# A change to a kernel

A Trainium2 kernel in Tile. Each change is traced through the code before it is run; then its result is given, and at the end why.

## The kernel

This version passes the check below. Parts that the changes do not touch are left out, as marked.

~~~python
from contextlib import ExitStack, contextmanager
import numpy as np
import concourse.bass as bass
import concourse.tile as tile
from concourse import mybir
from concourse._compat import with_exitstack
F32 = mybir.dt.float32
F16 = mybir.dt.float16
BF16 = mybir.dt.bfloat16
I32 = mybir.dt.int32
AF = mybir.ActivationFunctionType
ALU = mybir.AluOpType
AX = mybir.AxisListType
P = 128
D = 128
LN_EPS = 1e-5
BN_EPS = 1e-5
G = 8
W = 152
AHEAD = 3
BEHIND = 1
CB = 4
KG = 65
UE = 256
UT = UE // P
UG = P * G // UE
WC = 256
WOVER = 32
QB = 7
class Plan:
    def __init__(self, n_nodes: int, n_edges: int):
        self.n_nodes, self.n_edges = n_nodes, n_edges
        self.windows, u = [], 0
        while u < UG * KG:
            n = 1
            while u + n < UG * KG and self.reach(u * UE, (u + n + 1) * UE) <= WC:
                n += 1
            self.windows.append((u, n))
            u += n
    def reach(self, a: int, b: int) -> float:
        nodes = self.n_nodes * ((b / self.n_edges) ** 2 - (a / self.n_edges) ** 2)
        return nodes * (1 + 4 / (b - a) ** 0.5) + 2
    def below(self, e: int) -> int:
        q = e / self.n_edges
        return int(self.n_nodes * (q * q - 8 * q * (q * (1 - q) / self.n_edges) ** 0.5)) - 1
    def above(self, e: int) -> int:
        q = e / self.n_edges
        return int(self.n_nodes * (q * q + 8 * q * (q * (1 - q) / self.n_edges) ** 0.5)) + 2
    def unit(self, u: int) -> int:
        return min(WOVER, int(2 * np.ceil(self.reach(u * UE, (u + 1) * UE) / 2)))
    def group(self, s: int) -> int:
        b = min((s + 1) * P * G, self.n_edges)
        return min(W, int(8 * np.ceil(self.reach(s * P * G, b) / 8)))
def runs(widths):
    first = 0
    for i in range(1, len(widths) + 1):
        if i == len(widths) or widths[i] != widths[first]:
            yield first, i - first, widths[first]
            first = i
@with_exitstack
def gnn_kernel(ctx: ExitStack, tc: tile.TileContext, t: dict, out: bass.AP):
    nc = tc.nc
    x, src, dst, edge_attr = t["x"], t["src"], t["dst"], t["edge_attr_128"]
    N, E = x.shape[0], src.shape[0]
    NB = -(-N // P)
    NF = N // P
    assert N % P and E % G == 0
    GE = P * G
    NGF = E // GE
    RP = (E - NGF * GE) // G
    assert RP > 0
    NG = NGF + 1
    assert NG <= P and KG < NGF
    NCH = -(-NB // CB)
    NX = N // P
    LX = max(q for q in range(1, 7) if NX % q == 0)
    NW = -(-N // W)
    NU, NUA = KG * UG, NG * UG
    NT = KG * G
    NQ = -(-NB // QB)
    assert NB == NQ * QB
    plan = Plan(N, E)
    windows = plan.windows
    window_of = {u: c for c, (a, n) in enumerate(windows) for u in range(a, a + n)}
    pairs = [min(2, len(windows) - c) for c in range(0, len(windows), 2)]
    CODES = NB * max(plan.unit(u) for u in range(NU))
    MID = CODES // 2
    const = ctx.enter_context(tc.tile_pool(name="const", bufs=1))
    big = ctx.enter_context(tc.tile_pool(name="big", bufs=1))
    dram = ctx.enter_context(tc.tile_pool(name="dram", bufs=1, space=bass.MemoryType.DRAM))
    ps_e = ctx.enter_context(tc.tile_pool(name="ps_e", bufs=2, space=bass.MemoryType.PSUM))
    ps_c = ctx.enter_context(tc.tile_pool(name="ps_c", bufs=1, space=bass.MemoryType.PSUM))
    psum = ctx.enter_context(ExitStack())
    ps_a = psum.enter_context(tc.tile_pool(name="ps_a", bufs=3, space=bass.MemoryType.PSUM))
    ps_n = psum.enter_context(tc.tile_pool(name="ps_n", bufs=1, space=bass.MemoryType.PSUM))
    small = ctx.enter_context(tc.tile_pool(name="small", bufs=3))
    work = ctx.enter_context(tc.tile_pool(name="work", bufs=3))
    edge = ctx.enter_context(tc.tile_pool(name="edge", bufs=3))
    acc = big.tile([P, N + WC], F32)
    srcs = big.tile([P, NG * G], I32)
    dloc = big.tile([P, NG, G], F32)
    slo = big.tile([P, NT], F32)
    code = big.tile([P, NT], F32)
    brow = const.tile([1, NG], I32)
    hrow = const.tile([1, len(windows)], I32)
    urow = const.tile([1, NU], I32)
    wrow = const.tile([1, NG], I32)
    total = const.tile([1, 1], I32)
    tables = [dram.tile([N, D], F32, name=f"table{i}") for i in range(4)]
    resid = dram.tile([N, D], F32, name="resid")
    counts = [dram.tile([P, NQ, n, QB, WC], F16, name=f"counts{c}") for c, n in enumerate(pairs)]
    def chunks():
        for c in range(NCH):
            b0 = c * CB
            n0 = b0 * P
            yield c, b0, n0, min(CB * P, N - n0)
    def rows_io(eng, view, tl, b0, w, store):
        n0, nb = b0 * P, w // P
        pairs = []
        if nb:
            pairs.append((view[n0 : n0 + nb * P].rearrange("(b p) d -> p b d", p=P), tl[:, :nb, :]))
        if w % P:
            pairs.append((view[n0 + nb * P : n0 + w], tl[: w % P, nb, :]))
        for d, s in pairs:
            eng.dma_start(d, s) if store else eng.dma_start(s, d)
    def load_nodes(view, b0, w):
        xs = work.tile([P, CB, D], F32, name="xs", bufs=4)
        if w % P:
            nc.vector.memset(xs[:, w // P, :], 0.0)
        rows_io(nc.sync, view, xs, b0, w, False)
        return xs
    def by_group(pool, v, name):
        a = pool.tile([NG, GE], I32, name=name)
        m = NGF // 32 * 32
        nc.vector.memset(a[m:], -1)
        nc.sync.dma_start(a[:m], v[: m * GE].rearrange("(g e) -> g e", e=GE))
        nc.sync.dma_start(a[m:NGF], v[m * GE : NGF * GE].rearrange("(g e) -> g e", e=GE))
        nc.sync.dma_start(a[NGF:, : E - NGF * GE], v[NGF * GE :].rearrange("(o e) -> o e", o=1))
        return a
    depth = [0]
    @contextmanager
    def in_order(*more_engines):
        with ExitStack() as stack:
            if not depth[0]:
                stack.enter_context(tc.manual_schedule(engines={
                    mybir.EngineType.DVE, mybir.EngineType.PE, mybir.EngineType.Activation,
                    *more_engines}))
            depth[0] += 1
            yield
            depth[0] -= 1
# ... lines 151 to 153 left out
    pre = first.enter_context(tc.tile_pool(name="prep", bufs=1))
    def first_rows(v):
        return (v[: P * NX].rearrange("(p b) d -> p b d", p=P),
                v[P * NX :].rearrange("(p b) d -> p b d", b=1))
    x_rows, x_over = first_rows(x)
    table_rows, table_over = first_rows(tables[0])
    x_first = pre.tile([P, NX, D], F32)
    x_last = pre.tile([N - P * NX, 1, D], F32)
# ... lines 162 to 168 left out
    chunk_ends = [n0 + w for _, _, n0, w in chunks()]
    def reached(end, places, edges):
        return next((at for at in places if plan.below(at * edges) >= end), None)
    gine_ends = {e: reached(e, range(1, NG), GE) for e in chunk_ends}
# ... lines 173 to 175 left out
    diff = const.tile([P, P], I32)
    nc.gpsimd.iota(diff, pattern=[[1, P]], base=0, channel_multiplier=-1)
    ident = const.tile([P, P], F32)
    nc.vector.tensor_scalar(ident, diff, 0.0, None, op0=ALU.is_equal)
    ident16 = const.tile([P, P], F16)
    nc.vector.tensor_copy(ident16, ident)
    ident_b = const.tile([P, P], BF16)
    nc.vector.tensor_copy(ident_b, ident)
    iota = const.tile([P, W], F32)
    nc.gpsimd.iota(iota, pattern=[[1, W]], base=0, channel_multiplier=0,
                   allow_small_or_imprecise_dtypes=True)
    numbers = ps_c.tile([P, 2 * 512], F32)
    cols = numbers[:, 2 * 512 - W :]
    nc.vector.tensor_copy(cols, iota)
    more = const.tile([P, NW], F32)
    nc.gpsimd.iota(more, pattern=[[W, NW]], base=W, channel_multiplier=0,
                   allow_small_or_imprecise_dtypes=True)
    ones = const.tile([1, P], F32)
    nc.vector.memset(ones, 1.0)
    eps_ln = const.tile([P, 1], F32)
    nc.vector.memset(eps_ln, LN_EPS)
    eps_bn = const.tile([P, 1], F32)
    nc.vector.memset(eps_bn, BN_EPS)
    nc.vector.memset(acc[:, N:], 0.0)
    def bank_a():
        return ps_a.tile([P, 512], F32, name="pa")
    def bank_e():
        return ps_e.tile([P, 512], F32, name="pe")
    def bank_n():
        return ps_n.tile([P, 512], F32, name="pn")
    def norm(xs, store):
        n, nb = xs.shape[0], xs.shape[1]
        st = small.tile([P, 6, 6], F32, name="st")
        mv = small.tile([P, 6, 2], F32, name="mv")
        for j in range(nb):
            nc.vector.bn_stats(st[:n, j, :], xs[:, j, :])
        for j in range(nb):
            nc.vector.bn_aggr(mv[:n, j, :], st[:n, j, :])
        rs = small.tile([P, 2, 6], F32, name="rs")
        nc.scalar.activation(rs[:n, 0, :nb], mv[:n, :nb, 1], AF.Sqrt, bias=eps_ln[:n], scale=1.0)
        def finish():
            nc.vector.reciprocal(rs[:n, 0, :nb], rs[:n, 0, :nb])
            nc.vector.scalar_tensor_tensor(rs[:n, 1, :nb], mv[:n, :nb, 0], -1.0, rs[:n, 0, :nb],
                                           op0=ALU.mult, op1=ALU.mult)
            for j in range(nb):
                bias, scale = rs[:n, 1, j : j + 1], rs[:n, 0, j : j + 1]
                if j < (nb + 1) // 2:
                    nc.scalar.activation(xs[:, j, :], xs[:, j, :], AF.Relu, bias=bias, scale=scale)
                else:
                    nc.gpsimd.tensor_scalar(xs[:, j, :], xs[:, j, :], scale, bias, op0=ALU.mult,
                                            op1=ALU.add)
            if nb > 1:
                late = xs[:, (nb + 1) // 2 :]
                nc.gpsimd.tensor_scalar_max(late, late, 0.0)
            store()
        return finish
    def product(bank, w_t, rhs, w):
        p = bank()
        nc.tensor.matmul(p[:, :w], w_t, rhs, start=True, stop=True)
        return p[:, :w]
    def rows_of(bank, z, w):
        pt = bank().rearrange("p (b d) -> p b d", d=D)
        for j in range(-(-w // P)):
            n = min(P, w - j * P)
            nc.tensor.transpose(pt[:n, j, :], z[:, j * P : j * P + n], ident)
        return pt
    def parts_of(w):
        if w // P:
            yield P, slice(0, w // P)
        if w % P:
            yield w % P, slice(w // P, w // P + 1)
    def staged(*stages, over=None):
        with in_order():
            steps = Steps(stages)
            for chunk in list(chunks()) if over is None else over:
                steps.begin(chunk)
                steps.step()
            steps.end()
    class Steps:
        def __init__(self, stages):
            self.stages, self.under_way = stages, []
        def begin(self, chunk):
            self.under_way.append([chunk, 0, None])
        def step(self):
            for at in reversed(self.under_way):
                at[2] = self.stages[at[1]](*at[0], at[2])
                at[1] += 1
            self.under_way = [at for at in self.under_way if at[1] < len(self.stages)]
        def end(self):
            while self.under_way:
                self.step()
    cols16 = numbers[:, : 2 * 512 - W].bitcast(F16)
    assert CODES <= cols16.shape[-1]
    row = const.tile([P, 1], F32)
    nc.gpsimd.iota(row, pattern=[[0, 1]], base=-MID, channel_multiplier=1,
                   allow_small_or_imprecise_dtypes=True)
    for b in range(0, CODES, P):
        n = min(P, CODES + CODES % 2 - b)
        blk = small.tile([P, P], F16, name="blk")
        nc.vector.tensor_scalar(blk, ident, 0.0, float(b), op0=ALU.mult, op1=ALU.add)
        nc.vector.tensor_scalar(blk, blk, row, None, op0=ALU.add)
        nc.tensor.transpose(cols16[:, b : b + n], blk[:n], ident16[:n, :n])
    def transposed(f, j, step, n):
        p_t = bank_a()
        v = f[:n, j : j + (P - 1) * step + 1 : step]
        nc.tensor.transpose(p_t[:, :n], v, ident[:n, :n])
        return p_t[:, :n]
    sg = pre.tile([NG, GE], F32)
    nc.vector.tensor_copy(sg, si)
    for j in range(G):
        nc.vector.tensor_scalar_max(srcs_g[:, :, j], transposed(sg, j, G, NG), 0.0)
    def norm_first(b, got):
        if b < NX:
            xs, to = x_first[:, b : b + LX], table_rows[:, b : b + LX]
        else:
            xs, to = x_last[:], table_over
        return norm(xs, lambda: nc.sync.dma_start(to, xs))
    staged(norm_first, lambda b, finish: finish(), over=[(b,) for b in range(0, NX + 1, LX)])
    with tc.tile_pool(name="prep2", bufs=1) as pre2:
        dg = pre.tile([NG, GE], F32)
        nc.vector.tensor_copy(dg, di)
        high = pre2.tile([NG, GE], F32)
        nc.vector.tensor_scalar(high, dg, 0.0, 1.0e6, op0=ALU.is_lt, op1=ALU.mult)
        nc.vector.tensor_add(high, high, dg)
        ends = pre2.tile([NG, 3 + 2 * UG], F32)
# ... lines 301 to 305 left out
        steps = pre2.tile([NG, GE - 1], F32)
        nc.vector.tensor_tensor(steps, high[:, 1:], high[:, : GE - 1], ALU.subtract)
        nc.vector.tensor_reduce(ends[:, 2:3], steps, AX.X, ALU.min)
        span = pre2.tile([NG, 1], F32)
        nc.vector.tensor_tensor(span, ends[:, 1:2], ends[:, 0:1], ALU.subtract)
        reach = pre2.tile([NG, NW], F32)
        extra = pre2.tile([NG, 1], F32)
        nc.vector.tensor_scalar(reach, more[:NG, :], span, None, op0=ALU.is_le, op1=ALU.add,
                                accum_out=extra)
        def in_rows(cols, name):
            p_r = bank_e()
            for i, col in enumerate(cols):
                nc.tensor.matmul(p_r[:1, i * NG : (i + 1) * NG], col, ident[:NG, :NG],
                                 start=True, stop=True)
            r = pre2.tile([1, len(cols), NG], F32, name=name)
            nc.vector.tensor_copy(r.rearrange("o c g -> o (c g)"), p_r[:1, : len(cols) * NG])
            return r
# ... lines 323 to 325 left out
        lo_u = pre2.tile([1, NUA], F32)
        nc.vector.tensor_copy(lo_u.rearrange("o (g h) -> o g h", h=UG), lo_r.rearrange("o h g -> o g h"))
        hi_u = pre2.tile([1, NUA], F32)
# ... lines 329 to 332 left out
        room = pre2.tile([1, NUA], F32)
        diff_r = pre2.tile([1, NUA], F32)
        bad = pre2.tile([1, 7], F32)
        def worst(i, n):
            nc.vector.tensor_reduce(bad[:, i : i + 1], diff_r[:, :n], AX.X, ALU.max)
# ... lines 338 to 347 left out
        first_u = pre2.tile([1, NU], F32)
# ... lines 349 to 364 left out
        for i, (u, end) in enumerate(early):
# ... lines 366 to 370 left out
        some = pre2.tile([1, 1], F32)
        nc.vector.tensor_reduce(some, bad, AX.X, ALU.max)
        nc.vector.tensor_scalar(total, some, 0.0, None, op0=ALU.is_ge)
        nc.vector.tensor_tensor(diff_r[:, :NU], lo_u[:, :NU], first_u, ALU.subtract)
        nc.vector.tensor_scalar(urow, diff_r[:, :NU], float(WC - 1), 0.0, op0=ALU.min, op1=ALU.max)
        def spread(r, n):
            p_b = bank_e()
            nc.tensor.matmul(p_b[:, :n], ones, r, start=True, stop=True)
            return p_b[:, :n]
        base_all = pre2.tile([P, NG], F32)
# ... lines 381 to 383 left out
        def by_tile(f, name):
            v = pre2.tile([P, KG, G], F32, name=name)
            for j in range(G):
                nc.vector.tensor_copy(v[:, :, j], transposed(f, j * P, 1, KG))
            return v
        s_t = by_tile(sg, "s_t").rearrange("p g j -> p (g j)")
        d_t = by_tile(dg, "d_t")
        block_i = pre2.tile([P, NT], I32)
        nc.vector.tensor_copy(block_i, s_t)
        nc.vector.tensor_scalar(block_i, block_i, 7, None, op0=ALU.arith_shift_right)
        block = pre2.tile([P, NT], F32)
# ... lines 395 to 407 left out
    vrows = const.tile([12, D], F32)
    at, r = {}, 0
# ... lines 410 to 413 left out
        at[name] = r
# ... lines 415 to 417 left out
    vcols = const.tile([P, 12], F32)
    nc.vector.tensor_copy(vcols, p_v[:, :12])
    def vec(name, layer=0):
        return vcols[:, at[name] + layer : at[name] + layer + 1]
    w0 = {}
    for name in ("L0_gnn_W1", "L0_gnn_W2"):
        w0[name] = const.tile([D, 2, D], F32, name=name)
        nc.sync.dma_start(w0[name], t[name].rearrange("l i o -> i l o"))
    w1 = {}
    for name in ("w1a", "w1b", "w2a", "w2b"):
        raw = small.tile([D, D], F32, name="wraw")
# ... lines 429 to 431 left out
        w1[name] = const.tile([D, D], F32, name=name)
        nc.vector.tensor_copy(w1[name], p_w[:, :D])
    own = {}
    for name in ("eps1", "eps2"):
        e = t["L1_gnn_" + name]
        own[name] = const.tile([P, 1], F32, name=name)
        nc.sync.dma_start(own[name], bass.AP(tensor=e.tensor, offset=e.offset, ap=[[0, P], [1, 1]]))
        nc.vector.tensor_scalar_add(own[name], own[name], 1.0)
    setup.close()
    full = edge_attr[: NGF * GE].rearrange("(g p j) d -> g p (j d)", p=P, j=G)
    rest = edge_attr[NGF * GE :].rearrange("(p j) d -> p (j d)", j=G)
    def load_rows(pool, g, n):
        rows = pool.tile([P, G, D], F32, name="rows", bufs=AHEAD + 2)
        to = rows.rearrange("p g d -> p (g d)")
        if n < P:
            nc.sync.dma_start(to[:n], rest)
        elif isinstance(g, int):
            nc.sync.dma_start(to, full[g])
        else:
            nc.sync.dma_start(to, full[bass.ds(g, 1)].rearrange("o p f -> (o p) f"))
        return rows
    def gather(table, n, idx):
        g = edge.tile([P, G, D], F32, name="g", bufs=8)
        for j in range(G):
            nc.gpsimd.indirect_dma_start(
                out=g[:n, j, :], out_offset=None, in_=table,
                in_offset=bass.IndirectOffsetOnAxis(ap=idx[:n, j : j + 1], axis=0))
        return g
    def places(dl, w):
        onehot = edge.tile([P, G, W], F32, name="onehot")[:, :, :w]
        nc.vector.tensor_tensor(onehot, cols[:, None, :w].to_broadcast([P, G, w]),
                                dl[:, :, None].to_broadcast([P, G, w]), ALU.is_equal)
        return onehot
    def sums(g, n, onehot, rows):
        if rows is not None:
            nc.vector.tensor_add(g[:n], g[:n], rows[:n])
            nc.scalar.activation(g[:n], g[:n], AF.Relu)
        pe = bank_e()[:, : onehot.shape[-1]]
        for j in range(G):
            nc.tensor.matmul(pe, g[:n, j, :], onehot[:n, j, :], start=j == 0, stop=j == G - 1)
        return pe
    class Places:
        def __init__(self, row, most):
            self.row, self.most, self.got = row, most, {}
        def ready(self, s):
            if s not in self.got:
                e = min(s + 8, self.row.shape[-1])
                _, got = nc.values_load_multi_w_load_instructions(
                    self.row[0:1, s:e], engines=[mybir.EngineType.DVE], min_val=0, max_val=self.most)
                self.got = dict(zip(range(s, e), got))
        def at(self, s, w):
            self.ready(s)
            return bass.ds(self.got[s], w)
    class Columns(Places):
        def __init__(self, bases):
            super().__init__(bases, N)
            self.late = []
        def add(self, s, sums):
            a = acc[:, self.at(s, sums.shape[-1])]
            nc.vector.tensor_add(a, a, sums)
        def later(self, s, sums, behind):
            self.late.append((s, sums))
            while len(self.late) > behind:
                self.add(*self.late.pop(0))
    class Counter:
        def __init__(self, pool, zero):
            self.pool, self.zero = pool, zero
            self.at = Places(urow, WC - 1)
            self.wins, self.late, self.chores = {}, [], []
            for c in range(2):
                self.clear(c)
            while self.chores:
                self.chores.pop(0)()
        def clear(self, c):
            if c < len(windows):
                win = self.wins[c] = self.pool.tile([P, NB, WC + WOVER], F16, name="win", bufs=2)
                flat = win.rearrange("p b w -> p (b w)").bitcast(F32)
                n = flat.shape[-1] // NQ
                for q in range(NQ):
                    self.chores.append(lambda v=flat[:, q * n : (q + 1) * n], n=n: nc.scalar.copy(
                        v, self.zero.to_broadcast([P, n])))
        def store(self, c):
            to = counts[c // 2][:, :, c % 2]
            v = self.wins[c].rearrange("p (q b) w -> p q b w", b=QB)[:, :, :, :WC]
            for q in range(NQ):
                self.chores.append(lambda q=q: nc.sync.dma_start(to[:, q], v[:, q]))
        def flush(self):
            while self.late:
                u, b, n, w, pa = self.late.pop(0)
                v = self.wins[window_of[u]][:, b : b + n, self.at.at(u, w)]
                nc.vector.tensor_add(v, v, pa[:, : n * w].rearrange("p (b w) -> p b w", w=w))
        def count(self, u):
            w = plan.unit(u)
            width = NB * w
            los, ats = [], []
            for j in range(UT):
                col = u * UT + j
                lo_j = self.pool.tile([P, P], F16, name="lo_j", bufs=2 * UT)
                nc.vector.tensor_scalar(lo_j, cols16[:, MID : MID + P], slo[:, col : col + 1], None,
                                        op0=ALU.is_equal)
                at_j = self.pool.tile([P, CODES], F16, name="at_j", bufs=2 * UT)
                nc.vector.tensor_scalar(at_j[:, :width], cols16[:, :width], code[:, col : col + 1],
                                        None, op0=ALU.is_equal)
                los.append(lo_j)
                ats.append(at_j)
            self.at.ready(max(u - 1, 0))
            self.flush()
            most = 512 // w
            per = -(-NB // -(-NB // most))
            for b in range(0, NB, per):
                n = min(per, NB - b)
                pa = bank_a()
                for j in range(UT):
                    nc.tensor.matmul(pa[:, : n * w], los[j], ats[j][:, b * w : (b + n) * w],
                                     start=j == 0, stop=j == UT - 1)
                self.late.append((u, b, n, w, pa))
            c = window_of[u]
            a, n = windows[c]
            if u == a and c:
                self.store(c - 1)
            if u == a + n // 2 and c:
                self.clear(c + 1)
            for _ in range(2 if u + 1 < a + n else len(self.chores)):
                if self.chores:
                    self.chores.pop(0)()
        def end(self):
            self.flush()
            self.store(len(windows) - 1)
            while self.chores:
                self.chores.pop(0)()
    def begin(table):
        for c, b0, n0, w in chunks():
            h = load_nodes(table, b0, w)
            pt = bank_a()
            for j in range(-(-w // P)):
                nc.tensor.transpose(pt[:, j * P : (j + 1) * P], h[:, j, :], ident)
            nc.scalar.copy(acc[:, n0 : n0 + w], pt[:, :w])
    def split(table, xp):
        def high(c, b0, n0, w, got):
            h = load_nodes(table, b0, w)
            b = slice(b0, b0 - (-w // P))
            nc.scalar.copy(xp[0][:, b], h[:, : -(-w // P)])
            return h[:, : -(-w // P)], b
        def middle(c, b0, n0, w, got):
            h, b = got
            nc.vector.tensor_tensor(h, h, xp[0][:, b], ALU.subtract)
            nc.scalar.copy(xp[1][:, b], h)
            return got
        def low(c, b0, n0, w, got):
            h, b = got
            nc.vector.tensor_tensor(xp[2][:, b], h, xp[1][:, b], ALU.subtract)
        staged(high, middle, low)
    def begin_of_parts(c, b0, n0, w, xp, scale):
        pt = bank_e()
        for j in range(-(-w // P)):
            for i in range(3):
                nc.tensor.matmul(pt[:, j * P : (j + 1) * P], xp[i][:, b0 + j, :], ident_b,
                                 start=i == 0, stop=i == 2)
        nc.scalar.activation(acc[:, n0 : n0 + w], pt[:, :w], AF.Copy, scale=scale)
    def gine_edges(pool, l, counter, nodes):
        table = tables[l]
        with in_order():
            if l == 0:
                begin(table)
            rows = {}
            steps, rest = Steps(nodes), list(chunks())
            cs = Columns(brow)
            half = min((a for a, _ in windows), key=lambda a: abs(2 * a - NU))
            first, last = (0, half) if l == 0 else (half, NU)
            u = first
            for s in range(NG):
                n = P if s < NGF else RP
                for r in range(s if s else 0, min(s + AHEAD + 1, NG)):
                    if r not in rows:
                        rows[r] = load_rows(pool, r, P if r < NGF else RP)
                g = gather(table, n, srcs[:, s * G : (s + 1) * G])
                onehot = places(dloc[:, s, :], plan.group(s))
                while u < last and (u - first) * (NG - 2) < (s + 1) * (last - first):
                    counter.count(u)
                    u += 1
                cs.ready(max(s - BEHIND, 0))
                cs.later(s, sums(g, n, onehot, rows.pop(s)), BEHIND)
                rows[s] = None
                steps.step()
                ready = gine_ends[rest[0][2] + rest[0][3]]
                if ready is not None and ready <= s + 1 - BEHIND:
                    steps.begin(rest.pop(0))
            counter.flush()
            while cs.late:
                cs.add(*cs.late.pop(0))
            for chunk in rest:
                steps.begin(chunk)
                steps.step()
            steps.end()
            if l:
                counter.end()
        anew(table, None, pool, nodes)
    def gin_edges(pool, l, nodes):
        table = tables[2 + l]
        xp = [pool.tile([P, NB, D], BF16, name=f"xp{i}") for i in range(3)]
        split(table, xp)
        with in_order():
            steps, rest = Steps(nodes), list(chunks())
            cs, ch = Columns(brow), Columns(hrow)
            pieces = [(c, q) for c in range(len(pairs)) for q in range(NQ)]
            own_terms = list(chunks()) if l == 0 else []
            done = 0
            def begin_nodes(s):
                c = done // NQ
                u = windows[2 * c][0] if c < len(pairs) else NU
                for chunk in list(rest):
                    end = chunk[2] + chunk[3]
                    counted, gathered = counted_ends[end], gine_ends[end]
                    by_counts = counted is not None and u >= counted
                    by_groups = gathered is not None and s >= gathered and (
                        u == NU or chunk[2] >= gathered_from)
# ... lines 648 to 652 left out
            def piece(c, q):
                nonlocal pa
                n = pairs[c]
                piece_t = pool.tile([P, QB * 2 * WC], F16, name="piece", bufs=5)
                flat = piece_t[:, : n * QB * WC]
                nc.sync.dma_start(flat, counts[c][:, q].rearrange("p n b w -> p (n b w)"))
                v = flat.rearrange("p (n b w) -> p n b w", b=QB, w=WC)
                if q == 0:
                    pa = bank_a()[:, : n * WC].rearrange("p (n w) -> p n w", w=WC)
                if q == NQ - 1:
                    ch.ready(2 * c)
                for b in range(QB):
                    for i in range(3):
                        nc.tensor.matmul(pa, xp[i][:, q * QB + b, :], v[:, :, b, :],
                                         start=q + b + i == 0,
                                         stop=q == NQ - 1 and b == QB - 1 and i == 2)
                if q == NQ - 1:
                    for k in range(n):
                        ch.add(2 * c + k, pa[:, k, :])
            def pieces_to(n):
                nonlocal done
                while done < min(n, len(pieces)):
                    piece(*pieces[done])
                    done += 1
                    for _ in range(5):
                        if own_terms:
                            begin_of_parts(*own_terms.pop(0), xp, own[f"eps{l + 1}"])
            for s in range(KG, NG):
                n = P if s < NGF else RP
                g = gather(table, n, srcs[:, s * G : (s + 1) * G])
                onehot = places(dloc[:, s, :], plan.group(s))
                pieces_to(max(3, -(-(s - KG + 1) * len(pieces) // (NG - KG - 1))))
                cs.ready(max(s - BEHIND, KG))
                cs.later(s, sums(g, n, onehot, None), BEHIND)
                steps.step()
                begin_nodes(s + 1 - BEHIND)
            while cs.late:
                cs.add(*cs.late.pop(0))
            for chunk in rest:
                steps.begin(chunk)
                steps.step()
            steps.end()
        anew(table, own[f"eps{l + 1}"], None, nodes)
    def anew(table, scale, pool, nodes):
        def own_term(rows, n, n0):
            h = work.tile([P, CB, D], F32, name="xs", bufs=4)
            nc.sync.dma_start(h[:n, 0, :], rows)
            pt = bank_a()
            nc.tensor.transpose(pt[:, :n], h[:n, 0, :], ident[:n, :n])
            to = acc[:, n0 : n0 + n] if isinstance(n0, int) else acc[:, bass.ds(n0, n)]
            nc.scalar.activation(to, pt[:, :n], AF.Copy, scale=1.0 if scale is None else scale)
        def of_windows(g, n):
            col = g * G
            idx = small.tile([P, G], I32, name="idx")
            dl = small.tile([P, G], F32, name="dl")
            if isinstance(g, int):
                nc.vector.tensor_copy(idx, srcs[:, col : col + G])
                nc.vector.tensor_scalar_add(dl, dloc[:, g, :], float(W))
                at_g = slice(g, g + 1)
            else:
                nc.vector.tensor_copy(idx, srcs[:, bass.ds(col, G)])
                nc.vector.tensor_scalar_add(
                    dl, dloc.rearrange("p g j -> p (g j)")[:, bass.ds(col, G)], float(W))
                at_g = bass.ds(g, 1)
            k = nc.values_load(wrow[0:1, at_g], min_val=1, max_val=NW)
            b = nc.values_load(brow[0:1, at_g], engines=[mybir.EngineType.DVE],
                               min_val=0, max_val=N)
            with tc.For_i(0, k) as i:
                nc.vector.tensor_scalar_add(dl, dl, -float(W))
                g_t = gather(table, n, idx)
                pe = sums(g_t, n, places(dl, W), load_rows(pool, g, n) if pool is not None else None)
                at_c = nc.s_assert_within(b + i * W, min_val=0, max_val=N)
                a = acc[:, bass.ds(at_c, W)]
                nc.vector.tensor_add(a, a, pe)
        with tc.If(nc.values_load(total[0:1, 0:1], min_val=0, max_val=1) > 0):
            with tc.For_i(0, NF) as b:
                own_term(table[bass.ds(b * P, P), :], P, b * P)
            own_term(table[NF * P :, :], N - NF * P, NF * P)
            with tc.For_i(0, NGF) as g:
                of_windows(g, P)
            of_windows(NGF, RP)
            staged(*nodes)
    def batch_norm(l):
        st = small.tile([P, NCH, 6], F32, name="bst")
        def first(c, b0, n0, w, got):
            p = product(bank_n, w0["L0_gnn_W1"][:, l, :], acc[:, n0 : n0 + w], w)
            nc.vector.bn_stats(st[:, c, :], p)
            nc.scalar.copy(acc[:, n0 : n0 + w], p)
        def end():
            mv = small.tile([P, 2], F32, name="bmv")
            nc.vector.bn_aggr(mv, st.rearrange("p c s -> p (c s)"))
            bn = small.tile([P, 5], F32, name="bn")
            nc.scalar.activation(bn[:, 0:1], mv[:, 1:2], AF.Sqrt, bias=eps_bn, scale=1.0)
            nc.vector.reciprocal(bn[:, 1:2], bn[:, 0:1])
            nc.vector.tensor_mul(bn[:, 2:3], bn[:, 1:2], vec("L0_gnn_gamma", l))
            nc.vector.tensor_add(bn[:, 3:4], mv[:, 0:1], vec("L0_gnn_b1", l))
            nc.vector.tensor_tensor(bn[:, 3:4], vec("L0_gnn_b1", l), bn[:, 3:4], ALU.subtract)
            nc.vector.tensor_mul(bn[:, 4:5], bn[:, 3:4], bn[:, 2:3])
            nc.vector.tensor_add(bn[:, 4:5], bn[:, 4:5], vec("L0_gnn_beta", l))
            return bn[:, 2:3], bn[:, 4:5]
        return (first,), end
    def store_rows(table, pt, b0, w):
        h = work.tile([P, CB, D], F32, name="h")
        for n, b in parts_of(w):
            nc.vector.tensor_copy(h[:n, b, :], pt[:n, b, :])
        rows_io(nc.sync, table, h, b0, w, True)
    def add_rows(xs, pt, w):
        for n, b in parts_of(w):
            nc.vector.tensor_add(xs[:n, b, :], xs[:n, b, :], pt[:n, b, :])
    def gine_nodes(l, scale, bias):
        def scaled(c, b0, n0, w, got):
            y = work.tile([P, CB * P], F32, name="y", bufs=2)
            nc.scalar.activation(y[:, :w], acc[:, n0 : n0 + w], AF.Relu, bias=bias, scale=scale)
            return y
        def second(c, b0, n0, w, y):
            p = product(bank_e, w0["L0_gnn_W2"][:, l, :], y[:, :w], w)
            z = acc[:, n0 : n0 + w] if l == 0 else work.tile([P, CB * P], F32, name="z", bufs=2)[:, :w]
            nc.scalar.activation(z, p, AF.Relu, bias=vec("L0_gnn_b2", l))
            return z
        def rows(c, b0, n0, w, z):
            return rows_of(bank_a, z, w)
        def residual(c, b0, n0, w, pt):
            xs = load_nodes(x, b0, w)
            add_rows(xs, pt, w)
            rows_io(nc.sync, resid, xs, b0, w, True)
            return norm(xs[:, : -(-w // P)],
                        lambda: rows_io(nc.sync, tables[2], xs, b0, w, True))
        if l == 0:
            staged(scaled, second, rows,
                   lambda c, b0, n0, w, pt: store_rows(tables[1], pt, b0, w))
        else:
            staged(scaled, second, rows, residual, lambda c, b0, n0, w, finish: finish())
    with tc.tile_pool(name="gine", bufs=1) as gine:
        zero = gine.tile([P, 1], F32)
        nc.vector.memset(zero, 0.0)
        counter = Counter(gine, zero)
        for l in range(2):
            stages, end = batch_norm(l)
            gine_edges(gine, l, counter, stages)
            gine_nodes(l, *end())
    psum.close()
    ps_a = psum.enter_context(tc.tile_pool(name="ps_p", bufs=2, space=bass.MemoryType.PSUM))
    ps_n = psum.enter_context(tc.tile_pool(name="ps_m", bufs=2, space=bass.MemoryType.PSUM))
    def gin_nodes(l):
        k = str(l + 1)
        def hidden(c, b0, n0, w, got):
            p = product(bank_n, w1[f"w{k}a"], acc[:, n0 : n0 + w], w)
            y = work.tile([P, CB * P], F32, name="y", bufs=2)
            nc.scalar.activation(y[:, :w], p, AF.Relu, bias=vec(f"L1_gnn_b{k}a"))
            return y
        def second(c, b0, n0, w, y):
            p = product(bank_n, w1[f"w{k}b"], y[:, :w], w)
            z = work.tile([P, CB * P], F32, name="z", bufs=2)[:, :w]
            nc.scalar.activation(z, p, AF.Identity if l else AF.Relu, bias=vec(f"L1_gnn_b{k}b"))
            if l == 0:
                nc.scalar.activation(acc[:, n0 : n0 + w], z, AF.Copy, scale=own["eps2"])
            return z
        def table_3(c, b0, n0, w, z):
            store_rows(tables[3], rows_of(bank_n, z, w), b0, w)
        def result(c, b0, n0, w, z):
            xs = load_nodes(resid, b0, w)
            add_rows(xs, rows_of(bank_n, z, w), w)
            rows_io(nc.sync, out, xs, b0, w, True)
        return hidden, second, (result if l else table_3)
    with tc.tile_pool(name="gin", bufs=1) as gin:
        for l in range(2):
            gin_edges(gin, l, gin_nodes(l))
_INS = ["x", "src", "dst", "edge_attr_128",
        "L0_gnn_W1", "L0_gnn_b1", "L0_gnn_gamma", "L0_gnn_beta", "L0_gnn_W2", "L0_gnn_b2",
        "L1_gnn_w1a", "L1_gnn_b1a", "L1_gnn_w1b", "L1_gnn_b1b", "L1_gnn_eps1",
        "L1_gnn_w2a", "L1_gnn_b2a", "L1_gnn_w2b", "L1_gnn_b2b", "L1_gnn_eps2"]
def kernel(**inputs):
    import concourse.bacc as bacc
    from concourse.bass_utils import run_bass_kernel_spmd
    nc = bacc.Bacc("TRN2", target_bir_lowering=False, num_devices=1)
    arrays, args = {}, {}
    for name in _INS:
        a = np.asarray(inputs[name])
        a = np.ascontiguousarray(a.reshape(1) if a.ndim == 0 else a)
        arrays[f"in_{name}"] = a
        args[name] = nc.dram_tensor(f"in_{name}", a.shape, mybir.dt.from_np(a.dtype),
                                    kind="ExternalInput").ap()
    out = nc.dram_tensor("out", arrays["in_x"].shape, F32, kind="ExternalOutput").ap()
# ... lines 836 to 840 left out
~~~

## The check

Each version is built for the chip and then run in the instruction-level simulator with its race detector on. The run must end, and the outputs must be finite and agree with the reference within bounds. A version can fail by a data race, a semaphore race, a deadlock, NaN or inf, wrong values, a read of memory that it has not written, or a refusal by the build. The simulator fills memory that was never written with NaN and refuses most reads of bytes that still belong to an earlier tile. Tile gives a tile its slot at its first write; tiles of one tag take their slots in the order in which the code first writes them, while other ready work may be reordered; a deadlock over slots is found when the kernel is built.

## Change 1, to the kernel above

~~~diff
--- before.py
+++ after.py
@@ -20,12 +20,12 @@
 AHEAD = 3
 BEHIND = 1
 CB = 4
-KG = 65
+KG = 70
 UE = 256
 UT = UE // P
 UG = P * G // UE
 WC = 256
-WOVER = 32
+WOVER = 30
 QB = 7
 class Plan:
     def __init__(self, n_nodes: int, n_edges: int):
@@ -95,7 +95,6 @@
     ps_n = psum.enter_context(tc.tile_pool(name="ps_n", bufs=1, space=bass.MemoryType.PSUM))
     small = ctx.enter_context(tc.tile_pool(name="small", bufs=3))
     work = ctx.enter_context(tc.tile_pool(name="work", bufs=3))
-    edge = ctx.enter_context(tc.tile_pool(name="edge", bufs=3))
     acc = big.tile([P, N + WC], F32)
     srcs = big.tile([P, NG * G], I32)
     dloc = big.tile([P, NG, G], F32)
@@ -106,7 +105,8 @@
     urow = const.tile([1, NU], I32)
     wrow = const.tile([1, NG], I32)
     total = const.tile([1, 1], I32)
-    tables = [dram.tile([N, D], F32, name=f"table{i}") for i in range(4)]
+    tables = [dram.tile([N, D], F32, name=f"table{i}") for i in range(3)]
+    tables.append(dram.tile([N, 3 * D], BF16, name="table3"))
     resid = dram.tile([N, D], F32, name="resid")
     counts = [dram.tile([P, NQ, n, QB, WC], F16, name=f"counts{c}") for c, n in enumerate(pairs)]
     def chunks():
@@ -123,8 +123,8 @@
             pairs.append((view[n0 + nb * P : n0 + w], tl[: w % P, nb, :]))
         for d, s in pairs:
             eng.dma_start(d, s) if store else eng.dma_start(s, d)
-    def load_nodes(view, b0, w):
-        xs = work.tile([P, CB, D], F32, name="xs", bufs=4)
+    def load_nodes(pool, view, b0, w):
+        xs = pool.tile([P, CB, D], F32, name="xs", bufs=4 if pool is work else 8)
         if w % P:
             nc.vector.memset(xs[:, w // P, :], 0.0)
         rows_io(nc.sync, view, xs, b0, w, False)
@@ -450,15 +450,21 @@
         else:
             nc.sync.dma_start(to, full[bass.ds(g, 1)].rearrange("o p f -> (o p) f"))
         return rows
-    def gather(table, n, idx):
-        g = edge.tile([P, G, D], F32, name="g", bufs=8)
+    def in_parts(table):
+        return table.shape[-1] == 3 * D
+    def gather(pool, table, n, idx):
+        if in_parts(table):
+            g = pool.tile([P, G, 3 * D], BF16, name="g", bufs=5)
+        else:
+            g = pool.tile([P, G, D], F32, name="g", bufs=8 if pool is edge else 6)
         for j in range(G):
             nc.gpsimd.indirect_dma_start(
                 out=g[:n, j, :], out_offset=None, in_=table,
                 in_offset=bass.IndirectOffsetOnAxis(ap=idx[:n, j : j + 1], axis=0))
         return g
-    def places(dl, w):
-        onehot = edge.tile([P, G, W], F32, name="onehot")[:, :, :w]
+    def places(pool, table, dl, w):
+        onehot = pool.tile([P, G, W], BF16 if in_parts(table) else F32, name="onehot",
+                           bufs=3)[:, :, :w]
         nc.vector.tensor_tensor(onehot, cols[:, None, :w].to_broadcast([P, G, w]),
                                 dl[:, :, None].to_broadcast([P, G, w]), ALU.is_equal)
         return onehot
@@ -467,8 +473,10 @@
             nc.vector.tensor_add(g[:n], g[:n], rows[:n])
             nc.scalar.activation(g[:n], g[:n], AF.Relu)
         pe = bank_e()[:, : onehot.shape[-1]]
-        for j in range(G):
-            nc.tensor.matmul(pe, g[:n, j, :], onehot[:n, j, :], start=j == 0, stop=j == G - 1)
+        terms = [(j, f) for j in range(G) for f in range(0, g.shape[-1], D)]
+        for j, f in terms:
+            nc.tensor.matmul(pe, g[:n, j, f : f + D], onehot[:n, j, :], start=(j, f) == terms[0],
+                             stop=(j, f) == terms[-1])
         return pe
     class Places:
         def __init__(self, row, most):
@@ -561,33 +569,39 @@
                 self.chores.pop(0)()
     def begin(table):
         for c, b0, n0, w in chunks():
-            h = load_nodes(table, b0, w)
+            h = load_nodes(work, table, b0, w)
             pt = bank_a()
             for j in range(-(-w // P)):
                 nc.tensor.transpose(pt[:, j * P : (j + 1) * P], h[:, j, :], ident)
             nc.scalar.copy(acc[:, n0 : n0 + w], pt[:, :w])
     def split(table, xp):
+        def part(b, i):
+            return xp[:, b, i * D : (i + 1) * D]
         def high(c, b0, n0, w, got):
-            h = load_nodes(table, b0, w)
+            h = load_nodes(work, table, b0, w)[:, : -(-w // P)]
             b = slice(b0, b0 - (-w // P))
-            nc.scalar.copy(xp[0][:, b], h[:, : -(-w // P)])
-            return h[:, : -(-w // P)], b
+            nc.scalar.copy(part(b, 0), h)
+            return h, b
         def middle(c, b0, n0, w, got):
             h, b = got
-            nc.vector.tensor_tensor(h, h, xp[0][:, b], ALU.subtract)
-            nc.scalar.copy(xp[1][:, b], h)
+            nc.vector.tensor_tensor(h, h, part(b, 0), ALU.subtract)
+            nc.scalar.copy(part(b, 1), h)
             return got
         def low(c, b0, n0, w, got):
             h, b = got
-            nc.vector.tensor_tensor(xp[2][:, b], h, xp[1][:, b], ALU.subtract)
+            nc.vector.tensor_tensor(part(b, 2), h, part(b, 1), ALU.subtract)
         staged(high, middle, low)
-    def begin_of_parts(c, b0, n0, w, xp, scale):
+    def load_parts(table, xp):
+        nc.vector.memset(xp[:, NB - 1], 0.0)
+        for c, b0, n0, w in chunks():
+            rows_io(nc.sync, table, xp[:, b0 : b0 - (-w // P)], b0, w, False)
+    def of_parts(xp, b, nb, scale, to):
         pt = bank_e()
-        for j in range(-(-w // P)):
+        for j in range(nb):
             for i in range(3):
-                nc.tensor.matmul(pt[:, j * P : (j + 1) * P], xp[i][:, b0 + j, :], ident_b,
-                                 start=i == 0, stop=i == 2)
-        nc.scalar.activation(acc[:, n0 : n0 + w], pt[:, :w], AF.Copy, scale=scale)
+                nc.tensor.matmul(pt[:, j * P : (j + 1) * P], xp[:, b + j, i * D : (i + 1) * D],
+                                 ident_b, start=i == 0, stop=i == 2)
+        nc.scalar.activation(to, pt[:, : to.shape[-1]], AF.Copy, scale=scale)
     def gine_edges(pool, l, counter, nodes):
         table = tables[l]
         with in_order():
@@ -604,8 +618,8 @@
                 for r in range(s if s else 0, min(s + AHEAD + 1, NG)):
                     if r not in rows:
                         rows[r] = load_rows(pool, r, P if r < NGF else RP)
-                g = gather(table, n, srcs[:, s * G : (s + 1) * G])
-                onehot = places(dloc[:, s, :], plan.group(s))
+                g = gather(edge, table, n, srcs[:, s * G : (s + 1) * G])
+                onehot = places(edge, table, dloc[:, s, :], plan.group(s))
                 while u < last and (u - first) * (NG - 2) < (s + 1) * (last - first):
                     counter.count(u)
                     u += 1
@@ -625,11 +639,11 @@
             steps.end()
             if l:
                 counter.end()
-        anew(table, None, pool, nodes)
+        anew(edge, table, None, pool, nodes)
     def gin_edges(pool, l, nodes):
         table = tables[2 + l]
-        xp = [pool.tile([P, NB, D], BF16, name=f"xp{i}") for i in range(3)]
-        split(table, xp)
+        xp = pool.tile([P, NB, 3 * D], BF16, name="xp")
+        (load_parts if in_parts(table) else split)(table, xp)
         with in_order():
             steps, rest = Steps(nodes), list(chunks())
             cs, ch = Columns(brow), Columns(hrow)
@@ -663,7 +677,7 @@
                     ch.ready(2 * c)
                 for b in range(QB):
                     for i in range(3):
-                        nc.tensor.matmul(pa, xp[i][:, q * QB + b, :], v[:, :, b, :],
+                        nc.tensor.matmul(pa, xp[:, q * QB + b, i * D : (i + 1) * D], v[:, :, b, :],
                                          start=q + b + i == 0,
                                          stop=q == NQ - 1 and b == QB - 1 and i == 2)
                 if q == NQ - 1:
@@ -676,11 +690,12 @@
                     done += 1
                     for _ in range(5):
                         if own_terms:
-                            begin_of_parts(*own_terms.pop(0), xp, own[f"eps{l + 1}"])
+                            _, b0, n0, w = own_terms.pop(0)
+                            of_parts(xp, b0, -(-w // P), own[f"eps{l + 1}"], acc[:, n0 : n0 + w])
             for s in range(KG, NG):
                 n = P if s < NGF else RP
-                g = gather(table, n, srcs[:, s * G : (s + 1) * G])
-                onehot = places(dloc[:, s, :], plan.group(s))
+                g = gather(pool, table, n, srcs[:, s * G : (s + 1) * G])
+                onehot = places(pool, table, dloc[:, s, :], plan.group(s))
                 pieces_to(max(3, -(-(s - KG + 1) * len(pieces) // (NG - KG - 1))))
                 cs.ready(max(s - BEHIND, KG))
                 cs.later(s, sums(g, n, onehot, None), BEHIND)
@@ -692,14 +707,20 @@
                 steps.begin(chunk)
                 steps.step()
             steps.end()
-        anew(table, own[f"eps{l + 1}"], None, nodes)
-    def anew(table, scale, pool, nodes):
+        anew(pool, table, own[f"eps{l + 1}"], None, nodes)
+    def anew(pool, table, scale, edge_rows, nodes):
         def own_term(rows, n, n0):
+            to = acc[:, n0 : n0 + n] if isinstance(n0, int) else acc[:, bass.ds(n0, n)]
+            if in_parts(table):
+                h = pool.tile([P, CB, 3 * D], BF16, name="h16", bufs=2)
+                nc.vector.memset(h[:, 0, :], 0.0)
+                nc.sync.dma_start(h[:n, 0, :], rows)
+                of_parts(h, 0, 1, scale, to)
+                return
             h = work.tile([P, CB, D], F32, name="xs", bufs=4)
             nc.sync.dma_start(h[:n, 0, :], rows)
             pt = bank_a()
             nc.tensor.transpose(pt[:, :n], h[:n, 0, :], ident[:n, :n])
-            to = acc[:, n0 : n0 + n] if isinstance(n0, int) else acc[:, bass.ds(n0, n)]
             nc.scalar.activation(to, pt[:, :n], AF.Copy, scale=1.0 if scale is None else scale)
         def of_windows(g, n):
             col = g * G
@@ -719,8 +740,9 @@
                                min_val=0, max_val=N)
             with tc.For_i(0, k) as i:
                 nc.vector.tensor_scalar_add(dl, dl, -float(W))
-                g_t = gather(table, n, idx)
-                pe = sums(g_t, n, places(dl, W), load_rows(pool, g, n) if pool is not None else None)
+                g_t = gather(pool, table, n, idx)
+                rows = load_rows(edge_rows, g, n) if edge_rows is not None else None
+                pe = sums(g_t, n, places(pool, table, dl, W), rows)
                 at_c = nc.s_assert_within(b + i * W, min_val=0, max_val=N)
                 a = acc[:, bass.ds(at_c, W)]
                 nc.vector.tensor_add(a, a, pe)
@@ -759,20 +781,22 @@
     def add_rows(xs, pt, w):
         for n, b in parts_of(w):
             nc.vector.tensor_add(xs[:n, b, :], xs[:n, b, :], pt[:n, b, :])
-    def gine_nodes(l, scale, bias):
+    def gine_nodes(l, pool, scale, bias):
         def scaled(c, b0, n0, w, got):
             y = work.tile([P, CB * P], F32, name="y", bufs=2)
             nc.scalar.activation(y[:, :w], acc[:, n0 : n0 + w], AF.Relu, bias=bias, scale=scale)
             return y
         def second(c, b0, n0, w, y):
             p = product(bank_e, w0["L0_gnn_W2"][:, l, :], y[:, :w], w)
-            z = acc[:, n0 : n0 + w] if l == 0 else work.tile([P, CB * P], F32, name="z", bufs=2)[:, :w]
+            z = acc[:, n0 : n0 + w]
+            if l:
+                z = work.tile([P, CB * P], F32, name="z", bufs=2)[:, :w]
             nc.scalar.activation(z, p, AF.Relu, bias=vec("L0_gnn_b2", l))
             return z
         def rows(c, b0, n0, w, z):
             return rows_of(bank_a, z, w)
         def residual(c, b0, n0, w, pt):
-            xs = load_nodes(x, b0, w)
+            xs = loaded.pop(c)
             add_rows(xs, pt, w)
             rows_io(nc.sync, resid, xs, b0, w, True)
             return norm(xs[:, : -(-w // P)],
@@ -781,19 +805,30 @@
             staged(scaled, second, rows,
                    lambda c, b0, n0, w, pt: store_rows(tables[1], pt, b0, w))
         else:
-            staged(scaled, second, rows, residual, lambda c, b0, n0, w, finish: finish())
-    with tc.tile_pool(name="gine", bufs=1) as gine:
+            loaded, ahead = {}, list(chunks())
+            def load(c, b0, n0, w, got):
+                while ahead and len(loaded) < 6:
+                    k, b, _, n = ahead.pop(0)
+                    loaded[k] = load_nodes(pool, x, b, n)
+                return scaled(c, b0, n0, w, got)
+            staged(load, second, rows, residual, lambda c, b0, n0, w, finish: finish())
+    with tc.tile_pool(name="edge", bufs=1) as edge, tc.tile_pool(name="gine", bufs=1) as gine:
         zero = gine.tile([P, 1], F32)
         nc.vector.memset(zero, 0.0)
         counter = Counter(gine, zero)
         for l in range(2):
             stages, end = batch_norm(l)
             gine_edges(gine, l, counter, stages)
-            gine_nodes(l, *end())
+            if l == 0:
+                with in_order():
+                    gine_nodes(l, None, *end())
+    residuals = ctx.enter_context(tc.tile_pool(name="residuals", bufs=1))
+    with in_order():
+        gine_nodes(1, residuals, *end())
     psum.close()
     ps_a = psum.enter_context(tc.tile_pool(name="ps_p", bufs=2, space=bass.MemoryType.PSUM))
     ps_n = psum.enter_context(tc.tile_pool(name="ps_m", bufs=2, space=bass.MemoryType.PSUM))
-    def gin_nodes(l):
+    def gin_nodes(l, pool):
         k = str(l + 1)
         def hidden(c, b0, n0, w, got):
             p = product(bank_n, w1[f"w{k}a"], acc[:, n0 : n0 + w], w)
@@ -807,16 +842,29 @@
             if l == 0:
                 nc.scalar.activation(acc[:, n0 : n0 + w], z, AF.Copy, scale=own["eps2"])
             return z
-        def table_3(c, b0, n0, w, z):
-            store_rows(tables[3], rows_of(bank_n, z, w), b0, w)
+        def high_part(c, b0, n0, w, z):
+            pt = rows_of(bank_n, z, w)
+            h = work.tile([P, CB, D], F32, name="h")
+            h16 = pool.tile([P, CB, 3 * D], BF16, name="h16", bufs=2)
+            for n, b in parts_of(w):
+                nc.scalar.copy(h16[:n, b, :D], pt[:n, b, :])
+                nc.vector.tensor_tensor(h[:n, b, :], pt[:n, b, :], h16[:n, b, :D], ALU.subtract)
+            return h, h16
+        def other_parts(c, b0, n0, w, got):
+            h, h16 = got
+            for n, b in parts_of(w):
+                nc.scalar.copy(h16[:n, b, D : 2 * D], h[:n, b, :])
+                nc.vector.tensor_tensor(h16[:n, b, 2 * D :], h[:n, b, :], h16[:n, b, D : 2 * D],
+                                        ALU.subtract)
+            rows_io(nc.sync, tables[3], h16, b0, w, True)
         def result(c, b0, n0, w, z):
-            xs = load_nodes(resid, b0, w)
+            xs = load_nodes(residuals, resid, b0, w)
             add_rows(xs, rows_of(bank_n, z, w), w)
             rows_io(nc.sync, out, xs, b0, w, True)
-        return hidden, second, (result if l else table_3)
-    with tc.tile_pool(name="gin", bufs=1) as gin:
-        for l in range(2):
-            gin_edges(gin, l, gin_nodes(l))
+        return (hidden, second, result) if l else (hidden, second, high_part, other_parts)
+    for l in range(2):
+        with tc.tile_pool(name=f"gin{l}", bufs=1) as gin:
+            gin_edges(gin, l, gin_nodes(l, gin))
 _INS = ["x", "src", "dst", "edge_attr_128",
         "L0_gnn_W1", "L0_gnn_b1", "L0_gnn_gamma", "L0_gnn_beta", "L0_gnn_W2", "L0_gnn_b2",
         "L1_gnn_w1a", "L1_gnn_b1a", "L1_gnn_w1b", "L1_gnn_b1b", "L1_gnn_eps1",
~~~

### Trace

1. The hunks in order.
 - `KG` 65 to 70, `WOVER` 32 to 30: sizes of `slo`, `code`, `urow`, the windows, `counts`, `win`, `CODES`.
 - The early `edge` pool is removed. `tables[3]` becomes `[N, 3*D]` BF16.
 - `load_nodes` takes a pool (tag `xs`, 4 or 8 slots).
 - `gather` and `places` take a pool and choose the dtype. `sums` runs over `(j, f)`.
 - `split`, `load_parts`, `of_parts` use one `xp` tile `[P, NB, 3*D]`.
 - `anew` gets a BF16 branch with tag `h16`.
 - `gine_nodes(1)` preloads into a `residuals` pool, after `edge` and `gine` have closed.
 - `gin_nodes(0)` writes three parts in `high_part` and `other_parts`. Each layer has its own `gin` pool.

2. `KG = 70`: `NU = 280`, `NT = 560`. `transposed(f, j * P, 1, KG)` reads `f[:70]` and fills 70 columns of a 512-column bank. If `spread` is called with `NU`, 280 is still below 512. `slo` and `code` grow by 160 bytes each. The pace in `gine_edges` scales with `last - first`, and both ends are derived from `NU`. `gin_edges` starts at `s = KG`, and `cs.ready(max(s - BEHIND, KG))` follows it. The lines of `begin_nodes` and of the preparation checks that are left out cannot be traced.

3. `WOVER = 30`: does a window write leave the tile? `urow` is clamped to 255 and the width is at most 30, so the end is 285, against `WC + WOVER = 286`. Clearing: `NB * 286` F16 is `NB * 143` F32, and over `NQ = NB / 7` pieces it is exactly 1001 each. No tail is left with NaN.

4. Banks held by `count`. Its results stay in `self.late` until the next `flush`, and `ps_a` has three slots. `NB` is not printed, so 49 is taken as an example that satisfies `NB == NQ * QB` and the code-table assertion. Width 30 gives `most = 17`, three groups of 17, 17, 15: three banks. Width 32 would give `most = 16` and four groups, one more than the slots. The cap of 30 keeps the later units admitted by `KG = 70` within three. For this `NB` no slot cycle arises. A unit that truly spans more than 30 nodes should be the business of the preparation checks feeding `total`; that they test this is partly in left-out lines, while `plan.unit` is the shared source of the width.

5. Codes: `CODES` is at most 49 * 30 = 1470 of the 1744 F16 columns. The last transpose has n = 62, an even count. The values stay within ±735, exact in F16.

6. `residual` reads `loaded.pop(c)`. Who wrote it? `Steps.step` runs the oldest chunk first. Step 0: `load` creates tiles 0 to 5. Steps 1 and 2 create none, because `len(loaded)` is 6. Step 3: `residual` pops 0, then `load` creates 6. Step 4: chunk 0 finishes and stores, 1 is popped, 7 is created, the eighth slot. Step 5: chunk 1 finishes, 2 is popped, and 8 needs slot 0, whose last reader was issued in step 4. In a middle step t the live tiles are t-3 to t+3, seven in all. At the end `ahead` is empty and every chunk was loaded before its pop. The unpacking `k, b, _, n` matches `(c, b0, n0, w)`. The ragged chunk's memset covers its last block before the partial load. Eight slots are enough.

7. `end()` now runs inside `in_order`. Its ACT and DVE operations are a chain in program order, after all `bn_stats` writes. `end` after the loop is the closure for l = 1, and `st` lives in `small`, which is still open. `counter.end()` runs before `gine` closes. The new `residuals` tiles take over that space, and Tile's releases depend on all accessors of the old tiles.

8. `edge` as a name: the closures test `pool is edge` only after the `with` has bound it. Later it remains bound to a closed pool and serves only for comparison; `gin_edges` passes its own pool.

9. `xp`, l = 0: `part(b, i)` has shape `[P, nb, D]`, the same as `h`. The three parts are high, middle, low, and all `NB` blocks are covered, with the ragged rows zeroed by `load_nodes`. l = 1: `load_parts` zeroes block `NB - 1` entirely, then loads chunk by chunk; the last goes to `xp[:w % P]` of that block. The other blocks are full, so no row stays NaN for the 128-row matmuls.

10. `tables[3]`: are all 384 columns written? `high_part` writes `:D`, `other_parts` writes `D:2D` and `2D:`, then stores. `parts_of` and `rows_io` use the same row counts. `h16` with two slots: `other_parts(c-1)` comes before `high_part(c)` in a step, so at most two are live. `h` has three. The DVE subtraction has one PSUM input and one SBUF input, starting on the same partition. ACT and DVE both read the bank `pt`, which could collide if nothing ordered them; Tile's bank tracking serializes two engines on one bank. The Trainium skill's PSUM page counts even read with read as a collision, so the two reads need an order; here the subtraction also reads the `h16` part that the ACT copy wrote, and so waits for that copy in any case.

11. `sums` with parts: `g[:n, j, f:f+D]` BF16 against `onehot` BF16, 24 matmuls, start only at (0, 0), stop only at (7, 256). The bank holds one group. 0 and 1 are exact in BF16, and three parts carry about fp32 precision. With F32, `range(0, D, D)` gives one term, as before. The indirect DMA keeps F32 to F32 or BF16 to BF16, no cast.

12. `of_parts` issues start and stop per block, and the groups run one after another on disjoint columns of a bank. The Trainium skill's PSUM page says `first_mm` clears bits, not data, so finished blocks survive. In `anew`, `h[:, 0, :]` is zeroed before the partial load, and `to` has width n.

13. SBUF with `NB = 49`, bytes per partition. The old peak, `edge` plus `gine`: 32768 + 14592 + 20480 + 56448 + 1024 + about 11760 = 137072. The new one: 47360 + 20480 + 56056 + 1024 + 11760 = 136680, plus about 400 for `slo`, `code` and `urow`. `gin0` plus `residuals`: 37632 + 35840 + 24576 + 14592 + 6144 + 16384 = 135168. `gin1` plus `residuals`: 37632 + 35840 + 30720 + 7296 + 6144 + 16384 = 134016. The growth is under 1 KiB on this assumption; the total cannot be formed, since N and left-out tiles are unknown.

14. PSUM: 2 + 2 + 3 + 1 = 8 banks, then 2 + 2 + 2 + 2 = 8. In the l = 0 nodes each `bank_n` tile is consumed in the stage that makes it, so two slots suffice.

15. Weighing: no certain fault was found. The remaining risks are space and what the left-out lines do with the new constants. The riskiest new access is `xp` at l = 1, read over 128 rows of the ragged block; `nc.vector.memset(xp[:, NB - 1], 0.0)` closes it. The forecast is a pass.

Verdict before the run: it passes the check (chance of passing: 80 in 100).

### Result

The version deadlocked.

~~~text
DeadlockException: Deadlock detected!
Tile xs_26077 (needed by I-26078, InstDMACopy from kernel.py::125) is waiting for a slot of tag 'xs' (without tag= or offset=, a tile's tag is its name) of pool 'residuals' (bufs=8); all of that tag's slots are held by xs_24247, xs_24572, xs_24682, xs_25055, xs_25220, xs_25520, xs_25630, xs_25990.
Tile h16_22436 (needed by I-22437, InstTensorCopy from kernel.py::850) is waiting for a slot of tag 'h16' (without tag= or offset=, a tile's tag is its name) of pool 'gin0' (bufs=2); all of that tag's slots are held by h16_22413, h16_22427.
If the tiles on a line above must be live at the same time, raise bufs= for their tag or give some of them another tag.
  line 884, in kernel: with tile.TileContext(nc) as tc:
~~~

## Trying a fix

Line 850 is `nc.scalar.copy(h16[:n, b, :D], pt[:n, b, :])`. `h16_22436` waits while `h16_22413` and `h16_22427` hold both slots. Step 10 is wrong: `reversed(self.under_way)` runs the newest chunk first, so `high_part` precedes the older chunk's `other_parts`. One chunk per step then needs two slots. Two chunks sharing a stage, one step behind another, need three; the seam where `for chunk in rest` begins another chunk before stepping likely pairs them. The numbers fit: 14 is one `second` and one `high_part`, 9 one `high_part`. The freeing `other_parts` copy is later on in-order ACT. The change's split into `high_part` and `other_parts` set this off; the `xs_26077` wait is later work. A repair must finish old chunks first; a third slot costs 3072 bytes per partition.

~~~diff
--- before.py
+++ after.py
@@ -258,5 +258,5 @@
             self.under_way.append([chunk, 0, None])
         def step(self):
-            for at in reversed(self.under_way):
+            for at in self.under_way:
                 at[2] = self.stages[at[1]](*at[0], at[2])
                 at[1] += 1
~~~

With the oldest chunk first, `other_parts` of the chunk ahead precedes both `high_part` calls of the pair, so at most two `h16` tiles are live. Of the chunk ahead, the `y`, `z` and `xs` tiles are likewise read before newer ones are written; the preload still peaks at seven of eight. No space is added. The order changes in every pipeline, but chunks use separate columns and rows. Three chunks in one stage, or a fault hidden behind the deadlock, remain the risks. Chance of passing: 78 in 100.

The patched version passed the check.

The run confirms that oldest-first order cures the fault; the patched version was not run on a chip. It gives up issuing a newer chunk's stage ahead of an older one's. "A repair must finish old chunks first" is too strong: a single stage would also serve. "`xs` tiles are likewise read before newer ones" fails for the preload, which writes six first. The `other_parts` copy is not itself what frees a slot: the store at the end of `other_parts` is the last reader of `h16`, and it waits for that copy. Which loop begins the pair rests on lines of `begin_nodes` that are left out; the spacings 14 and 9 show only that no `other_parts` was issued between the three tiles. `begin` still allows three chunks in one stage, which two slots cannot hold.

## Why change 1 failed

The deciding rule comes from the check's statement: a tile takes its slot at its first write. A fixed engine order therefore needs, at each first write, a slot whose releasing work neither stands later on that same engine nor waits for work that does. Before the change, `table_3` made and used its `h` within one stage, so no tile written there waited for a later stage of another chunk.

On a chip. The build stops while the instructions are being ordered, so no program exists and nothing reaches a chip.

The trace in hindsight. Step 10 went wrong: "`other_parts(c-1)` comes before `high_part(c)` in a step, so at most two are live". The printed `for at in reversed(self.under_way)` with `append` gives the opposite order, and one chunk per stage was assumed without reading `begin` beside `for chunk in rest`. Holding `h16` across two stages was new; that loop should have been run with two begins before a step.

The tile `y` of `hidden` also has two slots but is less tightly bound: Activation writes it and a PE matmul in `second` releases it, so the release is not queued behind the waiting write on one engine. That is no general guarantee, because the matmul also needs a `bank_n` slot, which Activation frees.

Step 6 has the same reversal. Recounted for the failing version: `load` runs before `residual`, so step 3 creates none, step 4 creates tile 6 and step 5 tile 7, with seven live at each creation. Its conclusion of eight being enough holds, since `staged` steps after every `begin`. In the patched version the order that steps 6 and 10 assumed is the real one.

To carry over. When a change to a software pipeline keeps a tile live from one stage to the next, count its slots in the order the step loop really runs the stages and with several items begun before one step. Check whether the releasing instruction, or anything it waits for, stands behind the waiting write on a fixed-order engine; here a DMA store releases the slot, but it waits for a later Activation copy.
